# A change to a kernel

A Trainium2 kernel in raw Bass. Each change is traced through the code before it is run; then its result is given, and at the end why.

## The inputs

The reference program's inputs, by name, type and shape:

~~~text
L0_attn_x: float32 [4, 1024, 256]
L0_attn_conv_w: float32 [256, 1, 4]
L0_attn_conv_b: float32 [256]
L0_attn_Win: float32 [256, 80]
L0_attn_b_in: float32 [80]
L0_attn_Wout: float32 [16, 256]
L0_attn_b_out: float32 [256]
L0_attn_A_log: float32 [16]
L0_ffn_gate_w: float32 [8, 256]
L0_ffn_gate_b: float32 [8]
L0_ffn_w1: float32 [8, 256, 1024]
L0_ffn_b1: float32 [8, 1024]
L0_ffn_w2: float32 [8, 1024, 256]
L0_ffn_b2: float32 [8, 256]
L1_attn_a: float32 [64, 64]
L1_attn_b: float32 [64, 64]
L1_attn_c: float32 [64, 64]
L1_ffn_w_gate: float32 [704, 256]
L1_ffn_w_up: float32 [704, 256]
L1_ffn_w_down: float32 [256, 704]
~~~

## The kernel

This version passes the check below. Parts that the changes do not touch are left out, as marked.

~~~python
from contextlib import ExitStack
import concourse.bass as bass
from concourse import mybir
F32 = mybir.dt.float32
I32 = mybir.dt.int32
U32 = mybir.dt.uint32
ALU = mybir.AluOpType
ACT = mybir.ActivationFunctionType
AX_X = mybir.AxisListType.X
P = 128
B, L, D = 4, 1024, 256
TB = L // P
NT = B * TB
KT = D // P
LN_EPS = 1e-5
NS = 16
TAPS = 4
PROJ = 3 * NS
E = 8
H = 1024
HT = H // P
SLOT_TILES = 2 * NT + E - 1
TAB = SLOT_TILES + 2
DUMMY = NT * P
XRING = 6
# ... lines 26 to 34 stand in the diff
VROWS = P
VLAST = 511
# ... lines 37 to 39 left out
FI = 704
FB = 16
# ... lines 42 to 47 left out
def build(nc, x, conv_w, conv_b, Win, b_in, Wout, b_out, A_log, gate_w, gate_b, w1, b1, w2, b2,
          ka, kb, kc, w_gate, w_up, w_down, out):
    ctx = ExitStack()
    with ctx:
        def sb(name, shape, dt=F32):
# ... lines 53 to 59 stand in the diff
        t_rows = nc.dram_tensor("t_rows", [P, NK, P], F32, kind="Internal").ap()
        w_rows = nc.dram_tensor("w_rows", [NK, P, KD], F32, kind="Internal").ap()
# ... lines 62 to 69 stand in the diff
        O_AT = W1_CUR + RAW + 2 * PAIRS * KD
        assert VROWS * (KD + 1) <= RAW + 2 * PAIRS * KD
        W1 = sb("W1", [P, O_AT + PAIRS * P])
        W2 = sb("W2", [P, E * HT * D])
        R = sb("R", [P, R_SIZE])
        X = sb("X", [P, NT, D])
        ident = sb("ident", [P, P])
        iota = sb("iota", [P, P])
        mv = sb("mv", [P, NT, 2])
        ve = sb("ve", [P, NT])
        rstd = sb("rstd", [P, NT])
        minus = sb("minus", [P, NT])
        stats = sb("stats", [P, 4, 6])
        neghalf = sb("neghalf", [P, 4])
        kac = sb("kac", [P, 2, KD])
        kk = sb("kk", [P, P])
# ... lines 86 to 91 stand in the diff
        def carve(region, at, *shape):
            n = 1
            for s in shape:
                n *= s
            v = region[:, at[0]:at[0] + n]
            at[0] += n
            if len(shape) > 1:
                names = "abcdef"[:len(shape)]
                v = v.rearrange("p (" + " ".join(names) + ") -> p " + " ".join(names),
                                **dict(zip(names, shape)))
# ... lines 102 to 116 stand in the diff
        xc = carve(W2, at, 2, KT, L)
        proj = carve(W2, at, NT, PROJ)
        assert at[0] <= E * HT * D
        at = [0]
        s_na, s_e, s_l, s_dA, s_Ab, s_Q, s_t1, s_t2 = [carve(W2, at, NT, NS) for _ in range(8)]
        at = [0]
        scanA = carve(R, at, L)
        scanC = carve(R, at, L)
        winr = carve(R, at, KT, 5 * NS)
# ... lines 126 to 137 left out
        woR = carve(R, at, D)
        gwr = carve(R, at, D)
        gwT = carve(R, at, KT, E)
# ... lines 141 to 147 stand in the diff
        kanorm = carve(R, at, KD)
        kmask = carve(R, at, 1)
        zero_rows = carve(R, at, D)
        before = carve(R, at, P)
# ... lines 152 to 154 left out
        at = [shared]
        r_p, r_t, r_oh1, r_oh2, r_p2, r_M, r_exc, r_slot = [carve(R, at, NT * E) for _ in range(8)]
        r_red = carve(R, at, 4, NT)
        r_s = carve(R, at, 2, NT)
        r_hi = carve(R, at, 2, NT)
        r_lo = carve(R, at, 2, NT)
        r_gate = carve(R, at, 2, NT)
        r_first = carve(R, at, E)
        r_tok = carve(R, at, NT)
        r_reset = carve(R, at, E, NT)
# ... lines 165 to 179 stand in the diff
        assert at[0] <= W1_CUR
        at = [W1_CUR]
        vw = carve(W1, at, VROWS, KD + 1)
        at = [W1_CUR]
# ... lines 184 to 187 left out
        at = [W1_CUR]
# ... lines 189 to 204 left out
        at = [0]
# ... lines 206 to 209 left out
        psum = [ctx.enter_context(nc.psum_tensor(f"bank{k}", [P, 2, 512], F32)) for k in range(4)]
        w1_cur = [W1[:, k * KT * H:(k + 1) * KT * H].rearrange("p (k n) -> p k n", k=KT) for k in range(2)]
        def bank(k):
            return psum[k // 2][:, k % 2, :]
        S = {}
        def s(name):
            if name not in S:
                S[name] = sem(name)
            return S[name]
# ... lines 219 to 223 left out
        def _(sp):
            sp.dma_start(cw, conv_w.rearrange("(k p) o t -> p k (o t)", p=P)).then_inc(s("consts_in"), 16)
            sp.dma_start(cb, conv_b.rearrange("(k p) -> p k", p=P), allow_slow_non_contiguous=True).then_inc(s("consts_in"), 16)
            sp.dma_start(X[:, 0:4, :], x_tiles[:, 0:4, :]).then_inc(s("x_in0"), 16)
            for k in range(KT):
# ... lines 229 to 234 stand in the diff
                sp.dma_start(X[:, 4 * g:4 * g + 4, :], x_tiles[:, 4 * g:4 * g + 4, :]).then_inc(s(f"x_in{g}"), 16)
            sp.dma_start(vw[NK:P, 0, 1:], kb).then_inc(s("late_in"), 16)
# ... lines 237 to 243 stand in the diff
                sp.dma_start(woR[32 * b:32 * b + NS, :], Wout).then_inc(s("wo_in"), 16)
# ... lines 245 to 257 stand in the diff
            for g in range(NT // 4):
# ... lines 259 to 269 stand in the diff
                if not first:
                    sp.wait_ge(s("h_done"), 2 * t - 2)
                sp.dma_start(w1_cur[k], rows).then_inc(s(f"w1_in{k}"), 16)
            sp.wait_ge(s("experts_ready"), 1)
# ... lines 274 to 299 left out
            for t in range(2, SLOT_TILES):
# ... lines 301 to 304 left out
                if t == 20:
                    sp.wait_ge(s("v_step"), 2 * half)
                    store_w(half).then_inc(s("w_stored1"), 16)
                    sp.dma_start(v_rows[0], vw[0:NK, half:P, 1:]).then_inc(s("v_stored0"), 16)
                    sp.wait_ge(s("kk_done"), P // 8)
# ... lines 310 to 316 stand in the diff
                    turn_direct((t - 24) // 2)
# ... lines 318 to 323 left out
                if t == 31:
                    sp.wait_ge(s("v_step"), 4 * half)
                    sp.dma_start(v_rows[1], vw[0:NK, half:P, 1:]).then_inc(s("v_stored1"), 16)
                if 41 <= t < 45:
                    load_carry(0, (t - 41) // 2, (t - 41) % 2 * (PAIRS // 2))
                if t == 50:
                    sp.wait_ge(s("v_step"), 8 * half)
                    sp.dma_start(v_rows[2], vw[0:NK, half:P, 1:]).then_inc(s("v_stored2"), 16)
# ... lines 332 to 345 left out
            sp.wait_ge(s("h_done"), 2 * SLOT_TILES)
# ... lines 347 to 349 left out
            sp.wait_ge(s("scattered0"), 16 * (SLOT_TILES // 2 + 1))
            sp.wait_ge(s("scattered1"), 16 * (SLOT_TILES // 2))
            for g in range(NT // 4):
                sp.dma_start(X[:, 4 * g:4 * g + 4, :], x2_tiles[:, 4 * g:4 * g + 4, :]).then_inc(s(f"x_in{g}"), 16)
            for n in range(2, BATCHES):
                load_in(n)
            with sp.Fori(0, NT) as i:
                sp.wait_ge(s("rows_done"), i + 1)
                sp.dma_start(out_tiles[:, bass.ds(i, 1), :], X[:, bass.ds(i, 1), :]).then_inc(s("stored"), 16)
            sp.wait_ge(s("stored"), 16 * NT)
# ... lines 360 to 365 stand in the diff
            nc.gpsimd.memset(xT[:, :, :, L + 1:L + 4], 0.0).then_inc(s("padded"), 1)
            nc.gpsimd.memset(xc[:, :, :, L - 1:L], 0.0).then_inc(s("padded"), 1)
# ... lines 368 to 375 left out
            nc.gpsimd.memset(kones, 1.0).then_inc(s("pool_consts"), 1)
            nc.gpsimd.memset(vw[:, :, 0:1], 0.0).then_inc(s("pool_consts"), 1)
            nc.gpsimd.memset(woR, 0.0).then_inc(s("wo_zero"), 1)
            nc.gpsimd.memset(ABC.rearrange("p a b c d -> p (a b c d)"), 0.0).then_inc(s("pool_step"), 1)
            pool.wait_ge(s("pool_step"), 3)
            nc.gpsimd.memset(ABC[:, 1, :, :, NS:NS + 1], 1.0).then_inc(s("abc_ones"), 1)
            nc.gpsimd.memset(ABC[:, 2, :, :, NS:NS + 1], 1.0).then_inc(s("abc_ones"), 1)
            nc.gpsimd.memset(zero_rows, 0.0).then_inc(s("rows_zero"), 1)
# ... lines 384 to 403 left out
            nc.gpsimd.memset(r_reset[:, :, 0:1], 0.0).then_inc(s("route_consts"), 1)
            def gather(t, k, own):
                nc.gpsimd.tensor_copy(gather_ids[k][:, :], table_id[:, bass.ds(t, 1)]).then_inc(s("gather_copied"), 1)
                pool.wait_ge(s("gather_copied"), own)
                pool.sem_inc(s("pool_passed"), 1)
# ... lines 409 to 411 left out
            def scatter_rows(t, k):
                nc.gpsimd.tensor_copy(scatter_ids[k][:, :], table_id[:, bass.ds(t, 1)]).then_inc(s("scatter_copied"), 1)
                pool.wait_ge(s("scatter_copied"), t + 1)
            def scatter(t, k):
                pool.wait_ge(s("y_ready"), t + 1)
                pool.sem_inc(s("pool_passed"), 1)
                pool.indirect_dma_start(out=x2_rows, in_=y_out[k], in_offset=None, compute_op=ALU.add,
# ... lines 419 to 433 stand in the diff
            def hand_over(t, k, landed):
                pool.wait_ge(s(f"scattered{k}"), landed)
                pool.sem_inc(s("y_free"), 1)
# ... lines 437 to 449 left out
            pool.wait_ge(s(f"gathered{SLOT_TILES % XRING}"), 16 * (ROUNDS + 1))
# ... lines 451 to 454 left out
            def link(ins):
                steps["n"] += 1
                ins.then_inc(s("pool_link"), 1)
                pool.wait_ge(s("pool_link"), steps["base"] + steps["n"])
# ... lines 459 to 463 left out
                pool.sem_inc(s("pool_passed"), 1)
# ... lines 465 to 508 left out
        def _(act):
            for name in ACT_CREDITS:
                act.sem_inc(s(name), 1)
# ... lines 512 to 514 left out
            for b in range(B):
# ... lines 516 to 521 stand in the diff
                                   bank(jj % 2).rearrange("p (k n) -> p k n", k=KT)).then_inc(s("xT_ready"), 1)
                act.wait_ge(s("xT_ready"), (b + 1) * (TB // 2))
                if b >= 2:
                    act.wait_ge(s("proj_done"), b - 1)
# ... lines 526 to 531 stand in the diff
            nc.scalar.activation(s_l, s_e, ACT.Ln, bias=1.0).then_inc(s("soft_log"), 1)
            act.wait_ge(s("dA_ready"), 1)
            nc.scalar.activation(s_Ab, s_dA, ACT.Exp).then_inc(s("Abar_ready"), 1)
# ... lines 535 to 578 stand in the diff
                e = expert(t)
                act.wait_ge(s("y_done"), t + 1)
                for hb in range(2):
                    act.wait_ge(s("h_done"), 2 * t + hb + 1)
                    for q in range(4 * hb, 4 * hb + 4):
                        last = nc.scalar.activation(hT[k][:, q, :], bank(2 + 2 * k + hb)[:, P * (q % 4):P * (q % 4 + 1)],
                                                    ACT.Relu, bias=b1T[:, bass.ds(e * HT + q, 1)])
                    last.then_inc(s("hT_ready"), 1)
            def x_cols(t, k):
                act.wait_ge(s("xg_used"), t + 1)
# ... lines 589 to 614 stand in the diff
                    act.wait_ge(s("wq_transposed"), n + 1)
                    n += 1
                    nc.scalar.copy(wguT[m][:, k, :], psum[1 + (n - 1) % 3].rearrange("p a n -> p (a n)")[:, 0:FI]
                                   ).then_inc(s("wqT_ready"), 1)
            for k in range(KT):
# ... lines 620 to 623 left out
                nc.scalar.copy(wdnT[0:FLAST, FT - 1, k * P:(k + 1) * P], src[0:FLAST, FT - 1, :]).then_inc(s("wqT_ready"), 1)
            for g in range(NT // 4):
                ln_apply(g, "ln2_root", "x2_ready", 3)
            for n in range(BATCHES):
                for m in range(SHIFTS + 1):
                    act.wait_ge(s("state_done"), (SHIFTS + 1) * n + m + 1)
                    nc.scalar.copy(carried[m][n % 2].rearrange("p q b j c -> p (q b j c)"),
                                   bank(n % 2)[:, 0:QUAD * B * CARRY * CH]).then_inc(s("state_read"), 1)
# ... lines 632 to 681 left out
        @block.tensor
# ... lines 683 to 691 stand in the diff
                        pe.wait_ge(s(f"x_in{(b * TB + 2 * jj) // 4}"), 16)
                    n = b * (TB // 2) + jj
                    if n >= 2:
                        pe.wait_ge(s("xT_ready"), n - 1)
                    for k in range(KT):
                        for j in range(2):
                            last = nc.tensor.transpose(bank(jj % 2)[:, 256 * k + P * j:256 * k + P * j + P],
                                                       X[:, b * TB + 2 * jj + j, k * P:(k + 1) * P], ident[:, :])
                    last.then_inc(s("x_transposed"), 1)
            def project(b):
                pe.wait_ge(s("convolved"), b + 1)
                if b == 0:
                    pe.wait_ge(s("w48_ready"), 1)
                if b >= 2:
                    pe.wait_ge(s("proj_read"), b - 1)
                for j in range(TB):
                    for k in range(KT):
                        last = nc.tensor.matmul(bank(4 + b % 2)[:, PROJ * j:PROJ * (j + 1)],
# ... lines 710 to 725 stand in the diff
            for kind in range(3):
                for j in range(TB):
                    last = nc.tensor.transpose(bank(2 * kind + j // 4)[:, P * (j % 4):P * (j % 4) + P],
                                               ABC[:, kind, j, :, :].rearrange("p b n -> p (b n)"), ident[:, :])
# ... lines 730 to 736 stand in the diff
                for i in range(4 * g, 4 * g + 4):
                    b, j = i // TB, i % TB
                    last = nc.tensor.matmul(psum[g % 2][:, (i % 4) // 2, 256 * (i % 2):256 * (i % 2) + 256],
# ... lines 740 to 792 stand in the diff
                    last = nc.tensor.transpose(bank(0)[:, P * kt:P * kt + P], xg[k][:, P * kt:P * kt + P], ident[:, :])
# ... lines 794 to 814 left out
            def expert(t):
                return pe.value_load(tile_expert[0:1, bass.ds(t, 1)], min_val=0, max_val=E - 1)
# ... lines 817 to 988 left out
        def _(dve):
# ... lines 990 to 992 left out
            def link(ins):
                chain[0] += 1
                ins.then_inc(s(scope["sem"]), 1)
                dve.wait_ge(s(scope["sem"]), scope["base"] + chain[0])
# ... lines 997 to 999 left out
            V.tensor_copy(ksum[:, 3:4], ksum[:, 0:1]).then_inc(s("ksum_ready"), 1)
# ... lines 1001 to 1008 left out
            V.tensor_scalar(w48b[:, :, NS:], w48b[:, :, NS:], 0.5, None, ALU.mult).then_inc(s("w48_ready"), 1)
            link(V.reciprocal(ksum[:, 1:2], ksum[:, 0:1]))
            V.tensor_scalar(kanorm, kar, ksum[:, 1:2], None, ALU.mult)
# ... lines 1012 to 1018 stand in the diff
            dve.wait_ge(s("a_exp"), 1)
# ... lines 1020 to 1036 left out
                last.then_inc(s("convolved"), 1)
            def proj_out(b):
# ... lines 1039 to 1044 stand in the diff
                proj_out(b - 1)
            proj_out(B - 1)
            dve.wait_ge(s("proj_read"), B)
# ... lines 1048 to 1053 left out
            V.tensor_copy(perm(2), tiles(proj[:, :, 2 * NS:])).then_inc(s("abc_ready"), 1)
# ... lines 1055 to 1065 left out
            V.tensor_tensor(perm(1), tiles(s_Q), tiles(proj[:, :, NS:2 * NS]), ALU.mult).then_inc(s("abc_ready"), 1)
            dve.wait_ge(s("scanA_ready"), 2)
            dve.wait_ge(s("abc_transposed"), 4)
            link(V.tensor_tensor_scan(scanC, scanA, psum[1][:, :, :].rearrange("p a n -> p (a n)"), 0.0, ALU.mult, ALU.add))
            dve.wait_ge(s("abc_transposed"), 6)
# ... lines 1071 to 1079 stand in the diff
                link(last)
# ... lines 1081 to 1083 left out
                V.tensor_scalar(ve[:, 4 * g:4 * g + 4], mv[:, 4 * g:4 * g + 4, 1], LN_EPS, None, ALU.add).then_inc(s(done), 1)
# ... lines 1085 to 1091 left out
            for g in range(NT // 4):
                ln1_in(g)
# ... lines 1094 to 1109 stand in the diff
                link(V.tensor_tensor(te(r_t), te(src), bt(r_gate[:, c, :]), ALU.is_equal))
                link(V.tensor_tensor(te(r_t), te(r_t), be(r_first), ALU.mult))
# ... lines 1112 to 1116 left out
            V.tensor_tensor(r_M, r_oh1, r_oh2, ALU.add).then_inc(s("picked"), 1)
# ... lines 1118 to 1130 left out
            for c, hot in enumerate((r_oh1, r_oh2)):
                link(V.tensor_tensor(r_t, hot, r_slot, ALU.mult))
# ... lines 1133 to 1165 stand in the diff
                    dve.wait_ge(s("v_step"), r + 1)
# ... lines 1167 to 1174 left out
                    V.scalar_tensor_tensor(out=vw[:, then, 1:], in0=a_1, scalar=vw[:, now, KD:KD + 1],
                                           in1=vw[:, now, 0:KD], op0=ALU.mult, op1=ALU.add).then_inc(s("v_step"), 1)
            def taps(c):
                dve.wait_ge(s("v_step"), 8 * c + 8)
                link(V.tensor_tensor(kprod, vw[:, 8 * c:8 * c + 8, 1:], c_1.unsqueeze(1).broadcast_to([P, 8, KD]), ALU.mult))
                V.tensor_reduce(kk[:, 8 * c:8 * c + 8], kprod, AX_X, ALU.add).then_inc(s("kk_done"), 1)
            def y_bias(t, k, e):
                dve.wait_ge(s("y_done"), t + 3)
                dve.wait_ge(s("y_free"), t + 1)
# ... lines 1184 to 1190 stand in the diff
                blocks = lambda v: v.rearrange("p (b f) -> p b f", f=FB)
                each = lambda v: v[0:n, 0:nb].unsqueeze(2).broadcast_to([n, nb, FB])
# ... lines 1193 to 1201 left out
                link(V.tensor_tensor(ww, ww, mm, ALU.add))
                link(V.tensor_tensor(ww, ww, mm, ALU.subtract))
# ... lines 1204 to 1210 stand in the diff
                    taps(t)
                elif t < 48:
# ... lines 1213 to 1374 left out
~~~

## The check

Each version is built for the chip and then run in the instruction-level simulator with its race detector on. The run must end, and the outputs must be finite and agree with the reference within bounds. A version can fail by a data race, a semaphore race, a deadlock, NaN or inf, wrong values, a read of memory that it has not written, or a refusal by the build. The simulator fills memory that was never written with NaN and refuses most reads of bytes that still belong to an earlier tile.

## Change 1, to the kernel above

~~~diff
--- before.py
+++ after.py
@@ -26,9 +26,8 @@
 ROUNDS = SLOT_TILES // XRING
 NK, KD = 64, 64
 CH = D // NK
-UNITS = 2 * NT
-LO_BUFS = 32
-LO_OF = ("pool", "act", "dve", "dve", "pool", "act", "dve", "dve")
+HOT = 8
+HOT_POOL = 6
 PAIRS = NK // 2
 QUAD = 4
 BATCHES = PAIRS // QUAD
@@ -53,7 +52,7 @@
             return ctx.enter_context(nc.sbuf_tensor(name, shape, dt))
         def sem(name):
             return ctx.enter_context(nc.semaphore(name))
-        x1_rows = nc.dram_tensor("x1_rows", [DUMMY + P, D + E], F32, kind="Internal").ap()
+        x1_rows = nc.dram_tensor("x1_rows", [DUMMY + P, D], F32, kind="Internal").ap()
         x2_rows = nc.dram_tensor("x2_rows", [DUMMY + P, D], F32, kind="Internal").ap()
         k_rows = nc.dram_tensor("k_rows", [NK, 2 * P], F32, kind="Internal").ap()
         o_rows = nc.dram_tensor("o_rows", [NK, KD + P], F32, kind="Internal").ap()
@@ -62,8 +61,7 @@
         v_rows = nc.dram_tensor("v_rows", [SHIFTS, NK, KD, KD], F32, kind="Internal").ap()
         x_tiles = x.rearrange("b (j p) d -> p (b j) d", p=P)
         out_tiles = out.rearrange("b (j p) d -> p (b j) d", p=P)
-        x1_tiles = x1_rows[0:DUMMY, 0:D].rearrange("(i p) d -> p i d", p=P)
-        p1_tiles = x1_rows[0:DUMMY, D:D + E].rearrange("(i p) d -> p i d", p=P)
+        x1_tiles = x1_rows[0:DUMMY, :].rearrange("(i p) d -> p i d", p=P)
         x2_tiles = x2_rows[0:DUMMY, :].rearrange("(i p) d -> p i d", p=P)
         W1_CUR = 2 * KT * H
         RAW = 2 * FT * D + KT * FI
@@ -86,6 +84,7 @@
         V_first = sb("V_first", [P, PAIRS, KD])
         b1T = sb("b1T", [P, E * HT])
         table_id = sb("table_id", [P, TAB], I32)
+        table_gate = sb("table_gate", [P, TAB])
         tile_expert = sb("tile_expert", [1, TAB], I32)
         gather_ids = [sb(f"gather_ids{s}", [P, 1], I32) for s in range(XRING)]
         scatter_ids = [sb(f"scatter_ids{s}", [P, 1], I32) for s in range(2)]
@@ -102,15 +101,15 @@
             return v
         at = [0]
         Xf = X[:, :, :].rearrange("p i d -> p (i d)")
-        xg = [carve(Xf, at, D + E) for _ in range(XRING)]
+        xg = [carve(Xf, at, D) for _ in range(XRING)]
         xgT = [carve(Xf, at, KT, P) for _ in range(2)]
         hT = [carve(Xf, at, HT, P) for _ in range(2)]
         y_out = [carve(Xf, at, D) for _ in range(2)]
         B2 = carve(Xf, at, E * D)
         wq_w, wq_m = carve(Xf, at, FI), carve(Xf, at, FI)
         kprod = carve(Xf, [at[0] - 2 * FI], 8, KD)
-        wq_max = carve(Xf, at, FI // FB)
-        wq_scale, wq_inv = [kk[:, k * (FI // FB):(k + 1) * (FI // FB)] for k in range(2)]
+        wq_max, wq_scale = [carve(Xf, at, FI // FB) for _ in range(2)]
+        wq_inv = kk[:, 0:FI // FB]
         assert at[0] <= NT * D
         at = [0]
         xT = carve(W2, at, 2, KT, L + 4)
@@ -141,7 +140,8 @@
         gbr = carve(R, at, E)
         b1r = carve(R, at, P)
         x1T = carve(R, at, 4, KT, P)
-        lgT = [scanA[:, 0:4 * P], scanA[:, 4 * P:]]
+        woT = scanA[:, 0:KT * P].rearrange("p (k n) -> p k n", k=KT)
+        woG, gsum = winr[:, 0, 0:E], winr[:, 1, 0:E]
         kar = carve(R, at, KD)
         ksum = carve(R, at, 8)
         kones = carve(R, at, P)
@@ -165,15 +165,15 @@
         r_ones = carve(R, at, P)
         r_e = carve(R, at, 4, E)
         r_dummy = carve(R, at, 1)
-        r_nlo = carve(R, at, 2, NT)
+        lo_cols = carve(R, at, 2, HOT // 2)
         r_tf = carve(R, at, 2, TAB)
         r_tx = carve(R, at, 2, TAB)
         assert at[0] <= R_SIZE, at[0]
+        at = [0]
+        hot_hi = [carve(R, at, 2, TAB) for _ in range(HOT)]
+        assert at[0] <= 2 * L
         x1T_flat = x1T.rearrange("p i k n -> p (i k n)")
-        hi_homes = ((V_first[:, :, :].rearrange("p h n -> p (h n)"), 28), (R[:, 0:2 * L], 28), (x1T_flat, 8))
-        hot_hi = [home[:, TAB * m:TAB * (m + 1)] for home, n in hi_homes for m in range(n)]
-        assert len(hot_hi) == UNITS
-        hot_lo = [W1[:, O_AT + P * m:O_AT + P * (m + 1)] for m in range(LO_BUFS)]
+        hot_lo = [x1T_flat[:, m * P:(m + 1) * P] for m in range(HOT)]
         T0 = R[:, 0:NK * P].rearrange("p (h n) -> p h n", h=NK)
         at = [0]
         G = carve(W1, at, NK, KD)
@@ -229,6 +229,7 @@
                 sp.dma_start(winr[:, k, :], Win[k * P:(k + 1) * P, :]).then_inc(s("consts_in"), 16)
             sp.dma_start(binr, b_in.rearrange("(a n) -> a n", a=1).broadcast_to([P, 5 * NS])).then_inc(s("consts_in"), 16)
             sp.dma_start(alog, A_log.rearrange("(a n) -> a n", a=1).broadcast_to([P, NS])).then_inc(s("consts_in"), 16)
+            sp.dma_start(gwr[0:E, :], gate_w).then_inc(s("gw_in"), 16)
             for k in range(2):
                 sp.dma_start(kar[k * NK:(k + 1) * NK, :], ka).then_inc(s("consts_in"), 16)
             for g in range(1, NT // 4):
@@ -237,7 +238,6 @@
             for k in range(2):
                 sp.dma_start(kac[k * NK:(k + 1) * NK, 1, :], kc).then_inc(s("late_in"), 16)
             sp.dma_start(gbr, gate_b.rearrange("(a n) -> a n", a=1).broadcast_to([P, E])).then_inc(s("late_in"), 16)
-            sp.dma_start(gwr[0:E, :], gate_w).then_inc(s("late_in"), 16)
             sp.dma_start(b1r[0:E * HT, :], b1.rearrange("e (q p) -> (e q) p", p=P)).then_inc(s("late_in"), 16)
             sp.wait_ge(s("wo_zero"), 1)
             for b in range(B):
@@ -245,13 +245,13 @@
                 sp.dma_start(woR[32 * b + NS:32 * b + NS + 1, :],
                              b_out.rearrange("(a n) -> a n", a=1)).then_inc(s("wo_in"), 16)
             sp.wait_ge(s("rows_zero"), 1)
-            sp.dma_start(x1_rows[DUMMY:DUMMY + P, 0:D], zero_rows).then_inc(s("x1_stored"), 16)
-            sp.dma_start(x1_rows[DUMMY:DUMMY + P, D:D + E], zero_rows[:, 0:E]).then_inc(s("x1_stored"), 16)
+            sp.dma_start(x1_rows[DUMMY:DUMMY + P, :], zero_rows).then_inc(s("x1_stored"), 16)
             sp.dma_start(x2_rows[DUMMY:DUMMY + P, :], zero_rows).then_inc(s("x1_stored"), 16)
             sp.dma_start(k_rows[:, 0:P], zero_rows[0:NK, 0:P]).then_inc(s("k_stored"), 16)
-            sp.wait_ge(s("late_in"), 16 * 6)
+            sp.wait_ge(s("late_in"), 16 * 5)
             sp.dma_start(o_rows[:, 0:KD], kac[0:NK, 1, :]).then_inc(s("k_stored"), 16)
             sp.wait_ge(s("abc_ready"), 3)
+            sp.wait_ge(s("logits_x"), B)
             for e in range(E):
                 sp.dma_start(W2[:, e * HT * D:(e + 1) * HT * D].rearrange("p (k n) -> p k n", k=HT),
                              w2[e].rearrange("(k p) n -> p k n", p=P)).then_inc(s("w2_in"), 16)
@@ -259,11 +259,8 @@
                 sp.wait_ge(s("x1_ready"), g + 1)
                 sp.dma_start(x1_tiles[:, 4 * g:4 * g + 4, :], X[:, 4 * g:4 * g + 4, :]).then_inc(s("x1_stored"), 16)
                 sp.dma_start(x2_tiles[:, 4 * g:4 * g + 4, :], X[:, 4 * g:4 * g + 4, :]).then_inc(s("x1_stored"), 16)
-            sp.wait_ge(s("x1_stored"), 16 * (3 + 2 * (NT // 4)))
-            sp.wait_ge(s("x1_transposed"), NT // 4)
+            sp.wait_ge(s("x1_stored"), 16 * (2 + 2 * (NT // 4)))
             sp.dma_start(B2, b2.rearrange("(a e) n -> a (e n)", a=1).broadcast_to([P, E * D])).then_inc(s("b2_in"), 16)
-            sp.wait_ge(s("probs_ready"), 1)
-            sp.dma_start(p1_tiles, r_p.rearrange("p (t e) -> p t e", e=E), allow_slow_non_contiguous=True).then_inc(s("p1_stored"), 16)
             def expert_up(t, k, first=False):
                 e = sp.value_load(tile_expert[0:1, bass.ds(t, 1)], min_val=0, max_val=E - 1)
                 rows = w1[bass.ds(e, 1)].rearrange("a (k p) n -> p (a k) n", p=P)
@@ -310,7 +307,6 @@
                     sp.dma_start(k_rows[:, P:2 * P], kk[NK:P, :]).then_inc(s("k_stored"), 16)
                     sp.dma_start(o_rows[:, KD:KD + P], kk[0:NK, :]).then_inc(s("k_stored"), 16)
                 if t == 24:
-                    sp.wait_ge(s("p1_stored"), 16)
                     sp.wait_ge(s("k_stored"), 16 * 4)
                     sp.wait_ge(s("v_stored0"), 16)
                 if 24 <= t < 40 and t % 2 == 0:
@@ -360,6 +356,7 @@
         @block.gpsimd
         def _(pool):
             pool.sem_inc(s("y_free"), 2)
+            pool.sem_inc(s("hot_lo_ready"), 1)
             nc.gpsimd.memset(ident[:, :], 0.0).then_inc(s("pool_step"), 1)
             nc.gpsimd.memset(before, 1.0).then_inc(s("pool_step"), 1)
             nc.gpsimd.memset(xT[:, :, :, 0:1], 0.0).then_inc(s("padded"), 1)
@@ -419,15 +416,17 @@
                                         out_offset=bass.IndirectOffsetOnAxis(ap=scatter_ids[k][:, :].bitcast(U32), axis=0)
                                         ).then_inc(s(f"scattered{k}"), 16)
             pool.wait_ge(s("places_ready"), 1)
-            for u in range(UNITS):
-                if LO_OF[u % 8] == "pool":
-                    if u >= LO_BUFS:
-                        pool.wait_ge(s("hot_used"), u - LO_BUFS + 1)
-                    nc.gpsimd.tensor_scalar(hot_lo[u % LO_BUFS], iota[:, :], r_lo[:, u % 2, u // 2:u // 2 + 1], None,
-                                            ALU.is_equal).then_inc(s("pool_lo"), 1)
+            with pool.Fori(0, NT - HOT // 2 + 1, HOT // 2) as i2:
+                pool.wait_ge(s("hot_lo_ready"), HOT_POOL * i2 + 1)
+                nc.gpsimd.tensor_copy(lo_cols, r_lo[:, :, bass.ds(i2, HOT // 2)]).then_inc(s("lo_copied"), HOT // 2)
+                pool.wait_ge(s("lo_copied"), i2 + HOT // 2)
+                for m in range(HOT_POOL):
+                    pool.wait_ge(s("hot_used"), 2 * i2 + (m + 1))
+                    pool.sem_inc(s("pool_passed"), 1)
+                    nc.gpsimd.tensor_scalar(hot_lo[m], iota[:, :], lo_cols[:, m % 2, m // 2:m // 2 + 1], None,
+                                            ALU.is_equal).then_inc(s("hot_lo_ready"), HOT // 2)
             pool.wait_ge(s("table_ready"), 1)
-            pool.wait_ge(s("x1_stored"), 16 * (3 + 2 * (NT // 4)))
-            pool.wait_ge(s("p1_stored"), 16)
+            pool.wait_ge(s("x1_stored"), 16 * (2 + 2 * (NT // 4)))
             for q in range(XRING):
                 gather(q, q, q + 1)
             scatter_rows(0, 0)
@@ -516,6 +515,7 @@
                 m = b % 2
                 if b >= 2:
                     act.wait_ge(s("convolved"), b - 1)
+                    act.wait_ge(s("logits_x"), b - 1)
                 for jj in range(TB // 2):
                     act.wait_ge(s("x_transposed"), b * (TB // 2) + jj + 1)
                     nc.scalar.copy(xT[:, m, :, 1 + 256 * jj:257 + 256 * jj],
@@ -526,6 +526,8 @@
                 for k in range(KT):
                     nc.scalar.activation(xc[:, m, k, 0:L - 1], xT[:, m, k, 0:L - 1], ACT.Identity, bias=cb[:, k:k + 1],
                                          scale=cw[:, k, 0:1]).then_inc(s("first_tap"), 1)
+            act.wait_ge(s("wo_turned"), 1)
+            nc.scalar.copy(woT.rearrange("p k n -> p (k n)"), bank(3)[:, 0:KT * P]).then_inc(s("woT_ready"), 1)
             act.wait_ge(s("soft_arg"), 1)
             nc.scalar.activation(s_e, s_na, ACT.Exp).then_inc(s("act_step"), 1)
             act.wait_ge(s("act_step"), 1)
@@ -535,44 +537,16 @@
             for k in range(2):
                 act.wait_ge(s("abc_transposed"), k + 1)
                 nc.scalar.copy(scanA[:, 512 * k:512 * k + 512], bank(k)).then_inc(s("scanA_ready"), 1)
-            def logits_out(g):
-                act.wait_ge(s("logits_turned"), g + 1)
-                if g >= 2:
-                    act.wait_ge(s("logits_done"), g - 1)
-                nc.scalar.copy(lgT[g % 2][0:E, :], bank(7)[0:E, :]).then_inc(s("lgT_ready"), 1)
             def ln_apply(g, root, done, n=4):
                 act.wait_ge(s(root), g + 1)
                 for j in range(4 * g, 4 * g + n):
                     last = nc.scalar.activation(X[:, j, :], X[:, j, :], ACT.Identity, bias=minus[:, j:j + 1],
                                                 scale=rstd[:, j:j + 1])
                 last.then_inc(s(done), 1)
-            def x1_out(g):
-                act.wait_ge(s("x1_transposed"), g + 1)
-                if g:
-                    act.wait_ge(s("logits_turned"), g)
-                nc.scalar.copy(x1T.rearrange("p i k n -> p (i k n)"),
-                               psum[2][:, :, :].rearrange("p a n -> p (a n)")).then_inc(s("x1T_ready"), 1)
-            for g in range(NT // 4 + 2):
-                if g < NT // 4:
-                    ln_apply(g, "ln1_root", "x1_ready")
-                if g >= 1 and g < NT // 4 + 1:
-                    x1_out(g - 1)
-                if g >= 2:
-                    logits_out(g - 2)
+            for g in range(NT // 4):
+                ln_apply(g, "ln1_root", "x1_ready")
             act.wait_ge(s("centered"), 1)
             nc.scalar.activation(r_t, r_p, ACT.Exp).then_inc(s("route_exp"), 1)
-            act.wait_ge(s("places_ready"), 1)
-            acts = [u for u in range(UNITS) if LO_OF[u % 8] == "act"]
-            for n, u in enumerate(acts):
-                if u >= LO_BUFS:
-                    act.wait_ge(s("hot_used"), u - LO_BUFS + 1)
-                nc.scalar.activation(hot_lo[u % LO_BUFS], iota[:, :], ACT.Square,
-                                     bias=r_nlo[:, u % 2, u // 2:u // 2 + 1]).then_inc(s("act_square"), 1)
-                if n % 2 == 1:
-                    act.wait_ge(s("act_square"), n + 1)
-                    for v in acts[n - 1:n + 1]:
-                        nc.scalar.activation(hot_lo[v % LO_BUFS], hot_lo[v % LO_BUFS], ACT.Relu, bias=1.0,
-                                             scale=-1.0).then_inc(s("act_lo"), 1)
             def expert(t):
                 return act.value_load(tile_expert[0:1, bass.ds(t, 1)], min_val=0, max_val=E - 1)
             def relu(t, k):
@@ -589,26 +563,20 @@
                 if not isinstance(t, int) or t > 1:
                     act.wait_ge(s("h_done"), 2 * t - 2)
                 nc.scalar.copy(xgT[k].rearrange("p k n -> p (k n)"), bank(0)[:, 0:D]).then_inc(s("xgT_ready"), 1)
-            def scale(t, q):
-                e = expert(t)
+            def scale(t, k):
                 act.wait_ge(s("y_biased"), t + 2)
-                nc.scalar.activation(y_out[q % 2], y_out[q % 2], ACT.Copy,
-                                     scale=xg[q][:, bass.ds(D + e, 1)]).then_inc(s("y_ready"), 1)
+                nc.scalar.activation(y_out[k], y_out[k], ACT.Copy,
+                                     scale=table_gate[:, bass.ds(t, 1)]).then_inc(s("y_ready"), 1)
             act.wait_ge(s("table_ready"), 1)
             x_cols(0, 0)
             x_cols(1, 1)
             relu(0, 0)
-            with act.Fori(0, ROUNDS) as i:
-                for q in range(XRING):
-                    t = i * XRING + q
-                    relu(t + 1, 1 - q % 2)
-                    x_cols(t + 2, q % 2)
-                    scale(t, q)
-            for t in range(ROUNDS * XRING, SLOT_TILES):
-                if t + 1 < SLOT_TILES:
-                    relu(t + 1, 1 - t % 2)
-                    x_cols(t + 2, t % 2)
-                scale(t, t % XRING)
+            with act.Fori(0, SLOT_TILES - 2, 2) as t2:
+                for k in range(2):
+                    relu(t2 + k + 1, 1 - k)
+                    x_cols(t2 + k + 2, k)
+                    scale(t2 + k, k)
+            scale(SLOT_TILES - 1, 0)
             n = 0
             for m in range(2):
                 for k in range(KT):
@@ -683,9 +651,10 @@
         def _(pe):
             for name in PE_CREDITS:
                 pe.sem_inc(s(name), 1)
+            pe.sem_inc(s("hot_used"), HOT)
             pe.wait_ge(s("pool_consts"), 6)
             pe.wait_ge(s("ksum_ready"), 1)
-            nc.tensor.matmul(bank(6)[:, 0:1], kones[0:NK, :], ksum[0:NK, 3:4], start=True, stop=True).then_inc(s("kmean_done"), 1)
+            nc.tensor.matmul(bank(2)[:, 0:1], kones[0:NK, :], ksum[0:NK, 3:4], start=True, stop=True).then_inc(s("kmean_done"), 1)
             def x_turned(b):
                 for jj in range(TB // 2):
                     if jj % 2 == 0:
@@ -710,16 +679,47 @@
                                                 xc[:, b % 2, k, P * j:P * (j + 1)], w48b[:, k, :],
                                                 start=(k == 0), stop=(k == KT - 1))
                 last.then_inc(s("proj_done"), 1)
+            def gate_turned():
+                pe.wait_ge(s("gw_in"), 16)
+                for k in range(KT):
+                    last = nc.tensor.transpose(bank(7)[:, P + k * E:P + (k + 1) * E], gwr[0:E, k * P:(k + 1) * P], ident[0:E, 0:E])
+                last.then_inc(s("gwT_done"), 1)
+            def logits_in(b):
+                pe.wait_ge(s("xT_ready"), (b + 1) * (TB // 2))
+                pe.wait_ge(s("gwT_ready"), 1)
+                for j in range(TB):
+                    i = b * TB + j
+                    for k in range(KT):
+                        last = nc.tensor.matmul(bank(6)[:, E * i:E * (i + 1)], xT[:, b % 2, k, 1 + P * j:1 + P * (j + 1)],
+                                                gwT[:, k, :], start=(i == 0 and k == 0), stop=False, skip_group_check=True)
+                last.then_inc(s("logits_x"), 1)
+            def out_turned():
+                pe.wait_ge(s("wo_in"), 16 * 2 * B)
+                for k in range(KT):
+                    last = nc.tensor.transpose(bank(3)[:, k * P:(k + 1) * P], woR[:, k * P:(k + 1) * P], ident[:, :])
+                last.then_inc(s("wo_turned"), 1)
             x_turned(0)
-            for b in range(1, B):
-                x_turned(b)
-                project(b - 1)
-            project(B - 1)
-            pe.wait_ge(s("late_in"), 16 * 6)
-            for k in range(KT):
-                last = nc.tensor.transpose(bank(6)[:, k * E:(k + 1) * E], gwr[0:E, k * P:(k + 1) * P], ident[0:E, 0:E])
-            last = nc.tensor.transpose(bank(7)[:, 0:E * HT], b1r[0:E * HT, :], ident[0:E * HT, 0:E * HT])
-            last.then_inc(s("gwT_done"), 1)
+            gate_turned()
+            x_turned(1)
+            logits_in(0)
+            project(0)
+            logits_in(1)
+            x_turned(2)
+            project(1)
+            x_turned(3)
+            out_turned()
+            logits_in(2)
+            project(2)
+            logits_in(3)
+            project(3)
+            pe.wait_ge(s("late_in"), 16 * 5)
+            nc.tensor.transpose(bank(7)[:, 0:E * HT], b1r[0:E * HT, :], ident[0:E * HT, 0:E * HT])
+            pe.wait_ge(s("woT_ready"), 1)
+            for at_, left in ((E * HT, woT), (E * HT + E, None)):
+                for k in range(KT):
+                    last = nc.tensor.matmul(bank(7)[:, at_:at_ + E], kones if left is None else left[:, k, :], gwT[:, k, :],
+                                            start=(k == 0), stop=(k == KT - 1), skip_group_check=True)
+            last.then_inc(s("woG_done"), 1)
             pe.wait_ge(s("abc_ones"), 2)
             pe.wait_ge(s("abc_ready"), 3)
             pe.wait_ge(s("proj_read"), B)
@@ -730,7 +730,6 @@
                     if j % 4 == 3:
                         last.then_inc(s("abc_transposed"), 1)
             pe.wait_ge(s("scanC_ready"), 2)
-            pe.wait_ge(s("wo_in"), 16 * 2 * B)
             def out_rows(g):
                 if g >= 2:
                     pe.wait_ge(s("y1_read"), g - 1)
@@ -740,53 +739,30 @@
                                             scanC[32 * b:32 * b + NS + 1, P * j:P * (j + 1)],
                                             woR[32 * b:32 * b + NS + 1, :], start=True, stop=True)
                 last.then_inc(s("y1_done"), 1)
-            def gate_rows(g):
-                pe.wait_ge(s("x1_ready"), g + 1)
+            def logits(g):
                 if g:
-                    pe.wait_ge(s("x1T_ready"), g)
-                for i in range(4):
-                    for k in range(KT):
-                        last = nc.tensor.transpose(psum[2][:, i // 2, 256 * (i % 2) + P * k:256 * (i % 2) + P * k + P],
-                                                   X[:, 4 * g + i, P * k:P * (k + 1)], ident[:, :])
-                last.then_inc(s("x1_transposed"), 1)
-            def logits(g):
-                pe.wait_ge(s("x1T_ready"), g + 1)
-                if g:
-                    pe.wait_ge(s("lgT_ready"), g)
-                for k in range(KT):
-                    last = nc.tensor.matmul(bank(7)[0:E, :].rearrange("p (i n) -> p i n", i=4), gwT[:, k, :],
-                                            x1T[:, :, k, :], start=(k == 0), stop=(k == KT - 1))
-                last.then_inc(s("logits_turned"), 1)
-            def logits_back(g):
-                pe.wait_ge(s("lgT_ready"), g + 1)
-                for i in range(4):
-                    last = nc.tensor.transpose(bank(6)[:, E * (4 * g + i):E * (4 * g + i + 1)],
-                                               lgT[g % 2][0:E, P * i:P * (i + 1)], ident[0:E, 0:E])
+                    pe.wait_ge(s("logits_done"), g)
+                for i in range(4 * g, 4 * g + 4):
+                    b, j = i // TB, i % TB
+                    last = nc.tensor.matmul(bank(6)[:, E * i:E * (i + 1)], scanC[32 * b:32 * b + NS + 1, P * j:P * (j + 1)],
+                                            woG[32 * b:32 * b + NS + 1, :], start=False, stop=True, skip_group_check=True)
                 last.then_inc(s("logits_done"), 1)
-            pe.wait_ge(s("gwT_ready"), 1)
-            for g in range(NT // 4 + 4):
-                if g < NT // 4:
-                    out_rows(g)
-                if 2 <= g < NT // 4 + 2:
-                    gate_rows(g - 2)
-                if 3 <= g < NT // 4 + 3:
-                    logits(g - 3)
-                if g >= 4:
-                    logits_back(g - 4)
+            out_rows(0)
+            pe.wait_ge(s("woG_ready"), 1)
+            for g in range(NT // 4):
+                if g + 1 < NT // 4:
+                    out_rows(g + 1)
+                logits(g)
             pe.wait_ge(s("picked"), 1)
             nc.tensor.matmul(bank(0)[:, 0:NT * E], before, r_M, start=True, stop=True).then_inc(s("ranks_done"), 1)
             nc.tensor.matmul(bank(1)[:, 0:NT * E], r_ones, r_M, start=True, stop=True).then_inc(s("ranks_done"), 1)
-            count = {"pool": 0, "act": 0, "dve": 0}
-            for u in range(UNITS):
-                lo = LO_OF[u % 8]
-                count[lo] += 1
-                if lo == "pool":
-                    pe.wait_ge(s("pool_lo"), count[lo])
-                elif lo == "act":
-                    pe.wait_ge(s("act_lo"), count[lo])
-                pe.wait_ge(s("hot_ready"), u + 1)
-                nc.tensor.matmul(bank(2)[:, 0:TAB], hot_lo[u % LO_BUFS], hot_hi[u], start=(u == 0), stop=(u == UNITS - 1)
-                                 ).then_inc(s("hot_used"), 1)
+            with pe.Fori(0, NT - HOT // 2 + 1, HOT // 2) as i2:
+                for c in range(HOT):
+                    if c < HOT_POOL:
+                        pe.wait_ge(s("hot_lo_ready"), HOT_POOL * i2 + (HOT // 2 * (c + 1) + 1))
+                    pe.wait_ge(s("hot_ready"), 2 * i2 + (c + 1))
+                    nc.tensor.matmul(bank(2)[:, 0:2 * TAB], hot_lo[c], hot_hi[c].rearrange("p a n -> p (a n)"),
+                                     start=False, stop=False, skip_group_check=True).then_inc(s("hot_used"), 1)
             def x_rows(t, k, m):
                 pe.wait_ge(s(f"gathered{k}"), m * 16)
                 for kt in range(KT):
@@ -1012,7 +988,7 @@
             a_1, c_1 = kac[:, 0, :], kac[:, 1, :]
             link(V.tensor_copy(a_1, kar))
             dve.wait_ge(s("kmean_done"), 1)
-            link(V.tensor_scalar(kmask.bitcast(I32), bank(6)[:, 0:1], 1.0 / NK, 1e-4, ALU.mult, ALU.is_gt))
+            link(V.tensor_scalar(kmask.bitcast(I32), bank(2)[:, 0:1], 1.0 / NK, 1e-4, ALU.mult, ALU.is_gt))
             link(V.copy_predicated(a_1, kmask.bitcast(I32).broadcast_to([P, KD]), kanorm))
             link(V.tensor_copy(vw[0:NK, 0, 1:], kac[0:NK, 0, :]))
             dve.wait_ge(s("pool_consts"), 6)
@@ -1039,6 +1015,8 @@
                 dve.wait_ge(s("proj_done"), b + 1)
                 V.tensor_tensor(proj[:, b * TB:(b + 1) * TB, :], bank(4 + b % 2)[:, 0:TB * PROJ].rearrange("p (j n) -> p j n", n=PROJ),
                                 bin48.unsqueeze(1).broadcast_to([P, TB, PROJ]), ALU.add).then_inc(s("proj_read"), 1)
+            dve.wait_ge(s("gwT_done"), 1)
+            V.tensor_copy(gwT.rearrange("p k n -> p (k n)"), bank(7)[:, P:P + KT * E]).then_inc(s("gwT_ready"), 1)
             convolve(0)
             for b in range(1, B):
                 convolve(b)
@@ -1071,9 +1049,10 @@
             for k in range(2):
                 V.tensor_tensor(scanC[:, 512 * k:512 * k + 512], scanC[:, 512 * k:512 * k + 512], bank(4 + k),
                                 ALU.mult).then_inc(s("scanC_ready"), 1)
-            dve.wait_ge(s("gwT_done"), 1)
+            dve.wait_ge(s("woG_done"), 1)
             V.tensor_copy(b1T[:, :], bank(7)[:, 0:E * HT])
-            V.tensor_copy(gwT.rearrange("p k n -> p (k n)"), bank(6)[:, 0:KT * E]).then_inc(s("gwT_ready"), 1)
+            V.tensor_copy(woG, bank(7)[:, E * HT:E * HT + E])
+            V.tensor_copy(gsum, bank(7)[:, E * HT + E:E * HT + 2 * E]).then_inc(s("woG_ready"), 1)
             def ln_var(g, done):
                 for j in range(4):
                     last = V.bn_stats(stats[:, j, :], X[:, 4 * g + j, :])
@@ -1094,16 +1073,20 @@
             te = lambda v: v.rearrange("p (t e) -> p t e", e=E)
             bt = lambda v: v.unsqueeze(2).broadcast_to([P, NT, E])
             be = lambda v: v.unsqueeze(1).broadcast_to([P, NT, E])
+            dve.wait_ge(s("ln1_root"), NT // 4)
+            dve.wait_ge(s("late_in"), 16 * 5)
+            dve.wait_ge(s("route_consts"), 5)
+            link(V.tensor_tensor(te(r_t), be(gsum), bt(minus[:, :]), ALU.mult))
+            V.tensor_tensor(te(r_t), te(r_t), be(gbr), ALU.add)
             dve.wait_ge(s("logits_done"), NT // 4)
-            dve.wait_ge(s("route_consts"), 5)
-            link(V.tensor_tensor(te(r_p), te(bank(6)[:, 0:NT * E]), be(gbr), ALU.add))
+            link(V.tensor_tensor(te(r_p), te(bank(6)[:, 0:NT * E]), bt(rstd[:, :]), ALU.mult))
+            link(V.tensor_tensor(r_p, r_p, r_t, ALU.add))
             link(V.tensor_reduce(r_red[:, 0, :], te(r_p), AX_X, ALU.max))
             V.tensor_tensor(te(r_p), te(r_p), bt(r_red[:, 0, :]), ALU.subtract).then_inc(s("centered"), 1)
             dve.wait_ge(s("route_exp"), 1)
             link(V.tensor_reduce(r_red[:, 1, :], te(r_t), AX_X, ALU.add))
             link(V.reciprocal(r_red[:, 1, :], r_red[:, 1, :]))
-            V.tensor_tensor(te(r_p), te(r_t), bt(r_red[:, 1, :]), ALU.mult).then_inc(s("probs_ready"), 1)
-            dve.wait_ge(s("probs_ready"), 1)
+            link(V.tensor_tensor(te(r_p), te(r_t), bt(r_red[:, 1, :]), ALU.mult))
             src = r_p
             for c, hot in enumerate((r_oh1, r_oh2)):
                 link(V.tensor_reduce(r_gate[:, c, :], te(src), AX_X, ALU.max))
@@ -1133,33 +1116,30 @@
                 link(V.tensor_reduce(r_s[:, c, :], te(r_t), AX_X, ALU.add))
             link(V.tensor_scalar(r_hi, r_s, 1.0 / P, -(P - 1.0) / (2 * P), ALU.mult, ALU.add))
             link(V.tensor_scalar(r_hi, r_hi, RINT, RINT, ALU.add, ALU.subtract))
-            V.scalar_tensor_tensor(out=r_lo, in0=r_hi, scalar=-float(P), in1=r_s, op0=ALU.mult, op1=ALU.add)
-            V.scalar_tensor_tensor(out=r_nlo, in0=r_hi, scalar=float(P), in1=r_s, op0=ALU.mult, op1=ALU.subtract
+            V.scalar_tensor_tensor(out=r_lo, in0=r_hi, scalar=-float(P), in1=r_s, op0=ALU.mult, op1=ALU.add
                                    ).then_inc(s("places_ready"), 1)
-            dve.wait_ge(s("places_ready"), 1)
-            def expert_of(e):
-                dve.wait_ge(s("expert_step"), e)
-                if e == 0:
-                    V.tensor_scalar(r_tx[:, 0, :], iota[:, 0:TAB], r_e[:, 1, 0:1], None, ALU.is_ge).then_inc(s("expert_step"), 1)
-                elif e < E - 1:
-                    V.scalar_tensor_tensor(out=r_tx[:, e % 2, :], in0=iota[:, 0:TAB], scalar=r_e[:, 1, e:e + 1],
-                                           in1=r_tx[:, 1 - e % 2, :], op0=ALU.is_ge, op1=ALU.add).then_inc(s("expert_step"), 1)
-                else:
-                    V.tensor_copy(tile_expert[:, :], r_tx[0:1, (E - 2) % 2, :]).then_inc(s("experts_ready"), 1)
-            for u in range(UNITS):
-                i, c = u // 2, u % 2
-                if LO_OF[u % 8] == "dve":
-                    if u >= LO_BUFS:
-                        dve.wait_ge(s("hot_used"), u - LO_BUFS + 1)
-                    V.tensor_scalar(hot_lo[u % LO_BUFS], iota[:, :], r_lo[:, c, i:i + 1], None, ALU.is_equal)
-                V.tensor_scalar(hot_hi[u], iota[:, 0:TAB], r_hi[:, c, i:i + 1], r_tok[:, i:i + 1],
-                                ALU.is_equal, ALU.mult).then_inc(s("hot_ready"), 1)
-                if 4 <= u < 4 + E:
-                    expert_of(u - 4)
-            dve.wait_ge(s("hot_used"), UNITS)
-            tab = bank(2)[:, 0:TAB]
-            link(V.tensor_scalar(r_tf[:, 1, :], tab, 0.0, r_dummy, ALU.is_equal, ALU.mult))
-            link(V.scalar_tensor_tensor(out=r_tf[:, 0, :], in0=tab, scalar=-1.0, in1=r_tf[:, 1, :], op0=ALU.add, op1=ALU.add))
+            link(V.tensor_scalar(r_tx[:, 0, :], iota[:, 0:TAB], r_e[:, 1, 0:1], None, ALU.is_ge))
+            for e in range(1, E - 1):
+                link(V.scalar_tensor_tensor(out=r_tx[:, e % 2, :], in0=iota[:, 0:TAB], scalar=r_e[:, 1, e:e + 1],
+                                            in1=r_tx[:, 1 - e % 2, :], op0=ALU.is_ge, op1=ALU.add))
+            V.tensor_copy(tile_expert[:, :], r_tx[0:1, (E - 2) % 2, :]).then_inc(s("experts_ready"), 1)
+            link(V.memset(bank(2)[:, 0:2 * TAB], 0.0))
+            with dve.Fori(0, NT - HOT // 2 + 1, HOT // 2) as i2:
+                for m in range(HOT):
+                    i, c = i2 + m // 2, m % 2
+                    dve.wait_ge(s("hot_used"), 2 * i2 + (m + 1))
+                    if m >= HOT_POOL:
+                        V.tensor_scalar(hot_lo[m], iota[:, :], r_lo[:, c, bass.ds(i, 1)], None, ALU.is_equal)
+                    V.tensor_scalar(hot_hi[m][:, 0, :], iota[:, 0:TAB], r_hi[:, c, bass.ds(i, 1)],
+                                    r_tok[:, bass.ds(i, 1)], ALU.is_equal, ALU.mult)
+                    V.tensor_scalar(hot_hi[m][:, 1, :], iota[:, 0:TAB], r_hi[:, c, bass.ds(i, 1)],
+                                    r_gate[:, c, bass.ds(i, 1)], ALU.is_equal, ALU.mult).then_inc(s("hot_ready"), 1)
+            dve.wait_ge(s("hot_used"), 2 * NT + HOT)
+            tab = bank(2)[:, 0:2 * TAB].rearrange("p (a n) -> p a n", a=2)
+            V.tensor_copy(table_gate[:, :], tab[:, 1, :])
+            link(V.tensor_copy(r_tf[:, 0, :], tab[:, 0, :]))
+            link(V.tensor_scalar(r_tf[:, 1, :], r_tf[:, 0, :], 0.0, r_dummy, ALU.is_equal, ALU.mult))
+            link(V.scalar_tensor_tensor(out=r_tf[:, 0, :], in0=r_tf[:, 0, :], scalar=-1.0, in1=r_tf[:, 1, :], op0=ALU.add, op1=ALU.add))
             V.tensor_copy(table_id[:, :], r_tf[:, 0, :]).then_inc(s("table_ready"), 1)
             def v_steps(lo, hi):
                 for r in range(lo, min(hi, VLAST)):
@@ -1184,7 +1164,7 @@
                 V.tensor_tensor(y_out[k], bank(6)[:, 0:D], B2[:, bass.ds(e * D, D)], ALU.add).then_inc(s("y_biased"), 1)
             def expert(t):
                 return dve.value_load(tile_expert[0:1, bass.ds(t, 1)], min_val=0, max_val=E - 1)
-            dve.wait_ge(s("x1_stored"), 16 * (3 + 2 * (NT // 4)))
+            dve.wait_ge(s("x1_stored"), 16 * (2 + 2 * (NT // 4)))
             dve.wait_ge(s("b2_in"), 16)
             def quantize(dst, src, n, w):
                 nb = w // FB
@@ -1204,7 +1184,7 @@
                 return V.tensor_tensor(blocks(dst), blocks(ww), each(q_scale), ALU.mult)
             prep = [(wgu[m][0:(P if r < FT - 1 else FLAST), r, :], P if r < FT - 1 else FLAST, D)
                     for m in range(2) for r in range(FT)] + [(wdn[:, k, FHALF * a:FHALF * (a + 1)], P, FHALF) for k in range(KT) for a in range(2)]
-            dve.wait_ge(s("late_in"), 16 * 6)
+            dve.wait_ge(s("late_in"), 16 * 5)
             for t in range(SLOT_TILES):
                 if t < 16:
                     v_steps(8 * t, 8 * t + 8)
~~~

### Trace

1. Hunks in order.
- Constants: UNITS, LO_BUFS, LO_OF go; HOT=8, HOT_POOL=6 come.
- x1_rows narrows from D+E to D; p1_tiles goes. New SBUF table_gate [P,TAB].
- xg narrows to D; wq_scale moves to X, wq_inv to kk[:,0:44].
- woT in scanA; woG and gsum in winr; lgT goes. lo_cols replaces r_nlo; hot_hi at R[0:1168]; hot_lo in x1T.
- SP: gwr on its own semaphore gw_in; late_in 5; x1_stored 2+16; W2 load also waits logits_x; p1 store and x1_transposed wait go.
- Pool: looped hot_lo. ACT: logits_x wait, woT copy, gate transposition copies removed, scale uses table_gate, loop of 2.
- PE: kmean in bank 2, gate_turned (bank 7), logits_in (bank 6), out_turned (bank 3), woG/gsum (bank 7), logits onto bank 6, looped table in bank 2.
- DVE: gwT copied early, woG/gsum copies, new logit formula, looped hot_hi, table_gate.

2. Sizes. TAB is 71+2=73. hot_hi takes 8*146=1168 columns, below 2048. hot_lo is 8*128=1024, exactly x1T's 4*2*128. X holds 1536+512+2048+512+2048+1408+88=8152, under 8192. table_gate adds 292 bytes per partition. The table output is 146 fp32 columns, inside one bank.

3. Algebra. Is the new logit the old one? Old: gate times (v*rstd+minus), v = x plus the out-projection row. New: bank 6 holds x·gw plus scanC·woG, multiplied by rstd, plus minus*gsum+gbr. `left[:, k, :]` as lhsT is woT, contracting d against gwT: this is woR·gw, bias row included. kones gives the column sum of gwT on all partitions. The forms agree apart from rounding.

4. Bank 6 bits. `start=(i == 0 and k == 0)` clears the bank over all four quadrants once; i=0,k=1 adds; i=1,k=0 finds clear bits and overwrites, k=1 adds; i=31 the same. Does anything else start a group there before `logits`? kmean went to bank 2, project uses 4 and 5, the ABC transposes use banks 0 to 5, out_rows psum[0] and psum[1]. The sum survives. The Trainium skill's PSUM page states this one-first_mm idiom for disjoint columns.

5. Row tiles. `logits(g)` reads 17 rows starting at 32*b, so g=1 (b=0) and g=2 (b=1) write bank 6 from different row tiles. That could collide, as the PSUM page warns. The line `pe.wait_ge(s("logits_done"), g)` makes g=2 start only after g=1 finished. The interleaved out_rows writes banks 0 to 3.

6. Startup cycle? PE: x_turned(0), gate_turned (gw_in), x_turned(1), logits_in(0) with xT_ready 4 and gwT_ready. DVE copies gwT before convolve(0), needing only gwT_done. ACT at b=2 waits convolved 1, logits_x 1, later proj_done 1; PE gives logits_in(0), project(0), logits_in(1) before x_turned(2). x_turned(2), n=11, waits xT_ready 10, from ACT's b=2 copies. At b=3 ACT waits convolved 2, logits_x 2, proj_done 2; project(1) precedes x_turned(3). project(2) needs convolved 3 and proj_read 1; project(3) convolved 4 and proj_read 2. DVE alternates convolve(b), proj_out(b-1). No cycle in these lines.

7. xT lifetime. ACT refills slot b%2 at b=2 only after logits_x 1. s_na onward lie over xT in W2 (4096 of xT's 4112 columns). Could DVE write them while PE reads in logits_in(3)? logits_in(3) precedes project(3) on PE, whose matmuls complete in program order, and DVE passes proj_done 4 before `dve.wait_ge(s("proj_read"), B)`. The W2 DMA waits `logits_x` B itself. Indexing: ACT writes tokens from column 1, logits_in reads from 1+P*j, so the pads stay out.

8. woT and bank 3. out_turned waits wo_in 8*16, which follows wo_zero through SP, so woR is whole. ACT copies bank 3; PE waits woT_ready before the woG matmuls. scanA is rewritten by ACT only after abc_transposed, incremented later on PE than those matmuls. ACT's `wo_turned` wait follows its batch loop, and out_turned needs nothing later from ACT.

9. Bank 7. gwT columns 128..143 are read by DVE; PE's b1r transpose comes after gwT_ready, so PE and DVE do not meet. The two later groups start at columns 64 and 72; the second start clears bits of a finished group only. DVE reads after woG_done; PE reads woG after woG_ready. woG reuses winr; whether `shared` overlaps winr is in left-out lines.

10. late_in: kb 1, kac 2, gbr 1, b1r 1 is 5. x1_stored: 2 dummy stores plus 16 is 18. Both match the printed waits. The removed x1_transposed wait guarded PE reads of X that no longer exist; B2 still waits for all x1 stores.

11. Table loop semaphores. Fori(0,29,4) runs i2=0,4,...,28, eight trips. hot_used starts at 8. Trip 0 m=7 waits 8: met. i2=4,m=0 waits 9: the first matmul. i2=28,m=7 waits 64; total 72, as the final wait asks. hot_lo_ready starts at 1, Pool adds 4 six times, 24 a trip: PE c=0 waits 6*i2+5, c=5 waits 6*i2+25; the copy into lo_cols waits 6*i2+1, so earlier readers are finished. lo_copied waits i2+4. hot_ready waits 2*i2+c+1, one per m. For c=6,7 DVE writes hot_lo ahead of hot_hi in its strict FIFO, and the increment sits on the last. Pool and DVE wait on PE for the previous trip only, so the loop advances.

12. A compute increment of 4 is unusual: the skill overview says compute semaphores go up by 1, while DMA goes by 16. Does `then_inc(..., HOT // 2)` break? The waits are arithmetically consistent with 4; whether the builder refuses it is unshown in these lines, and remains a residual doubt.

13. Bank 2 accumulation. `link(V.memset(bank(2)[:, 0:2 * TAB], 0.0))`, then every matmul start=False. Overwrite where a bit is clear and adding onto zero both give the same sum. out_rows' reads of bank 2 are by DVE itself before the memset; hot_ready orders PE after it.

14. hot_hi overlaps scanA and 144 columns of scanC; DVE waited logits_done 8, which follows PE's last reads of scanC. hot_lo's x1T has no other printed user left.

15. r_lo loses its wait on places_ready on DVE; linked instructions issued after it have completed before the loop, so the value is there. r_t's unlinked add is likewise followed by a linked multiply before it is read. minus and rstd are covered by ln1_root 8.

16. Gates. table_gate takes r_gate, the top probabilities used before through xg; unfilled slots get 0. It is written ahead of table_ready, for which ACT waits. ACT's loop t2=0..68 handles scale 0..69, relu to 70, x_cols to 71; scale(70,0) ends it, with y_out parity 0. Counts equal the removed loop's. `pool_passed` gains 48 increments; no printed wait uses it.

17. Weighing: no fault follows from printed lines. The riskiest new access is the shared accumulation in bank 6 from changing row tiles, closed by `pe.wait_ge(s("logits_done"), g)`; next is the xT overlay, closed by proj_done after logits_in(3). Residual doubt lies in the increment of 4 and the unseen `shared`. The forecast is a pass.

Verdict before the run: it passes the check (chance of passing: 79 in 100).

### Result

The version passed the check. It also gave the right result on a Trainium2 chip.

## Why change 1 passed

A near version failed with a data race:

~~~text
PsumBankConflict: PSUM bank conflict (core 0): PE WRITE(bank3) and the earlier PE WRITE(bank3) both use PSUM bank 6, partitions 0-31, and nothing orders them: the earlier instruction is PE instruction #246 and engine PE is only synchronized with PE instructions through #234. PSUM collision: two Tensor Engine matmuls from different row tiles (stationary operands at SBUF partitions 0 and 32, tiling mode 32x128) write the same PSUM bank quadrant (partitions 0-127 and 0-127) without ordering. The PE array runs different row tiles of one tiling mode concurrently; on trn2 this is NRT error 1004 (PSUM_COLLISION) at 4 or more fp32 columns per matmul and silently wrong sums at 1-2 columns.
[cut]
~~~

From that version to this one:

~~~diff
--- before.py
+++ after.py
@@ -741,4 +741,6 @@
                 last.then_inc(s("y1_done"), 1)
             def logits(g):
+                if g:
+                    pe.wait_ge(s("logits_done"), g)
                 for i in range(4 * g, 4 * g + 4):
                     b, j = i // TB, i % TB
~~~

The new router logits add 17-row products onto bank 6: `scanC[32 * b:32 * b + NS + 1, ...]` as stationary operand, written with `start=False`. The operand's start partition picks the row tile, so the tile changes with `b`. With `TB` of 8 and four tiles per group, groups 0 and 1 have b=0 and groups 2 and 3 have b=1, with further changes at groups 4 and 6.

The only two lines that differ from the near version are `if g:` and `pe.wait_ge(s("logits_done"), g)`. Group 2 therefore waits for two increments, and so for all the b=0 matmuls. Without them the simulator reported a PE write on bank 6 not ordered after an earlier PE write there, PE instruction #246, stationary operands at SBUF partitions 0 and 32, with PE synchronized only through #234. This is likely the step from group 1 to group 2; the message does not name the groups.

The deciding rule is in the message and the PSUM skill page: different row tiles of one tiling mode may not write one bank quadrant unordered, and program order on the PE does not suffice. The chip result covers the version with the wait; no chip run of the near version is shown, and both sources give error 1004 or silently wrong sums.

The trace in hindsight. The forecast was right. Step 5 decided it: it named the change from b=0 to b=1 between groups 1 and 2 and closed it with the wait that the near version lacks. Step 17 kept that as the riskiest access.

The result settles the doubt in step 12, since the build accepted increments of `HOT // 2`, which is 4, and the doubt in steps 9 and 17 over `winr` and `shared`, at least as far as the check and the chip run show. Step 13 rested on left-out lines for which engine reads the `out_rows` results in bank 2.

To carry over. When a change makes TensorE matmuls of one tiling mode, with stationary operands at different 32-partition starts, accumulate into one PSUM bank quadrant, look for a completion wait or an explicit drain at each change of row tile, since queue order on the PE does not order those writes.
